# A change to a kernel

A Trainium2 kernel in Tile for eight cores. Each change is traced through the code before it is run; then its result is given, and at the end why.

## The inputs

From the reference program:

~~~python
kernel_name = 'mk_flamingo_gated_d1_seqx_r8_c1f298'
~~~

The reference program's inputs, by name, type and shape, before any split over the cores:

~~~text
x: bfloat16 [32, 64, 256]
ctx_2048: bfloat16 [32, 64, 256]
g_xattn: bfloat16 [1]
g_ffn: bfloat16 [1]
L0_xattn_Wq: bfloat16 [256, 256]
L0_xattn_bq: bfloat16 [256]
L0_xattn_Wkv: bfloat16 [256, 512]
L0_xattn_bkv: bfloat16 [512]
L0_xattn_Wp: bfloat16 [256, 256]
L0_xattn_bp: bfloat16 [256]
L0_ffn_router_weight: bfloat16 [8, 256]
L0_ffn_gate_up_proj: bfloat16 [8, 352, 256]
L0_ffn_down_proj: bfloat16 [8, 256, 176]
L0_ffn_sh_gate_w: bfloat16 [704, 256]
L0_ffn_sh_up_w: bfloat16 [704, 256]
L0_ffn_sh_down_w: bfloat16 [256, 704]
L0_ffn_shared_gate_w: bfloat16 [1, 256]
~~~

## The kernel

This version passes the check below.

~~~python
import numpy as np
import concourse.bass as bass
from concourse import mybir
from concourse.kernels.custom_comms.mesh import tile_mesh_allgather_device, tile_mesh_alltoall_device
AF = mybir.ActivationFunctionType
ALU = mybir.AluOpType
AX = mybir.AxisListType
ENG = mybir.EngineType
F32 = mybir.dt.float32
F16 = mybir.dt.float16
BF = mybir.dt.bfloat16
GROUPS = [list(range(8))]
CORE = ("core_a", "core_b", "hbm")
MAGIC = 12582912.0
NT = 16
LEAD = 7
def input_shard_spec():
    return {
        "L0_xattn_Wq": (None, CORE),
        "L0_xattn_bq": (CORE,),
    }
def kernel(tc, ins, outs):
    nc = tc.nc
    x = ins["x"][:, :, :].rearrange("b s d -> (b s) d")
    ctx = ins["ctx_2048"][:, :, :].rearrange("b s d -> (b s) d")
    out = outs[0][:, :, :].rearrange("b s d -> (b s) d")
    Wq, bq = ins["L0_xattn_Wq"], ins["L0_xattn_bq"]
    Wkv, bkv = ins["L0_xattn_Wkv"], ins["L0_xattn_bkv"]
    Wp, bp = ins["L0_xattn_Wp"], ins["L0_xattn_bp"]
    rw, gup, dwn = ins["L0_ffn_router_weight"], ins["L0_ffn_gate_up_proj"], ins["L0_ffn_down_proj"]
    sg, su, sd = ins["L0_ffn_sh_gate_w"], ins["L0_ffn_sh_up_w"], ins["L0_ffn_sh_down_w"]
    sgw = ins["L0_ffn_shared_gate_w"]
    pid = nc.partition_id()
    cst_np = np.zeros((128, 257), np.float32)
    cst_np[:, 0:128] = np.eye(128)
    for h in range(2):
        for d in range(16):
            cst_np[h * 16 + d, 128 + h * 32 + d] = 1.0
    cst_np[64:, 256] = 255.0
    cst_d = nc.inline_tensor(cst_np, name="cst_c")
    dd = nc.dram_tensor("down_cols", [256, 2176], BF)
    with (
        tc.sbuf_pool(name="const", bufs=1) as cp,
        tc.sbuf_pool(name="work", bufs=2) as wp,
        tc.sbuf_pool(name="epool", bufs=11) as ep,
        tc.psum_pool(name="ps1", bufs=2) as ps1,
        tc.psum_pool(name="ps2", bufs=3) as ps2,
        tc.psum_pool(name="ps3", bufs=1) as ps3,
    ):
        ctxT = cp.tile([128, 2, 2048], BF, name="ctxT")
        xT = cp.tile([128, 2, 2048], BF, name="xT")
        sqT = cp.tile([128, 2, 2048], BF, name="sqT")
        wkv = cp.tile([128, 2, 64], BF, name="wkv")
        bkv_s = cp.tile([128, 64], BF, name="bkv_s")
        wq = cp.tile([128, 2, 32], BF, name="wq")
        cst = cp.tile([128, 257], F32, name="cst")
        bqb = cp.tile([128, 32], BF, name="bqb")
        gts = cp.tile([128, 2], BF, name="gts")
        bpb = cp.tile([128, 256], BF, name="bpb")
        wps = cp.tile([128, 2, 256], BF, name="wps")
        rws = cp.tile([9, 256], BF, name="rws")
        xown = cp.tile([128, 2, 256], BF, name="xown")
        wgT = cp.tile([128, 2, 2112], BF, name="wgT")
        wuT = cp.tile([128, 2, 2112], BF, name="wuT")
        dT = cp.tile([128, 17, 256], BF, name="dT")
        ident = cst[:, 0:128]
        nc.vector.memset(bkv_s[:], 0.0)
        def tr(eng, dst, src, r0, r1):
            eng.dma_start_transpose(out=dst[:, :, r0:r1], in_=src[r0:r1, :])
        tbl = cp.tile([1, 1], F32, name="tbl")
        nc.vector.memset(tbl[:], 0.0)
        xh = cp.tile([128, 2, 256], BF, name="xh")
        tr(nc.sync, ctxT, ctx, 0, 512)
        with nc.allow_non_contiguous_dma(reason="column slices of the kv weights"):
            for p in range(2):
                nc.scalar.dma_start(
                    out=wkv[:, :, p * 32 : p * 32 + 32],
                    in_=Wkv[:, bass.ds(pid * 32 + p * 256, 32)].rearrange("(k p) n -> p k n", p=128),
                )
            nc.scalar.dma_start(
                out=bkv_s[0:1, :],
                in_=bkv[:].rearrange("(p n) -> p n", p=2)[:, bass.ds(pid * 32, 32)].unsqueeze(0),
            )
        nc.scalar.activation(tbl[:], tbl[:], AF.Sqrt)
        nc.gpsimd.dma_start(out=wq[:], in_=Wq[:, :].rearrange("(k p) n -> p k n", p=128))
        nc.gpsimd.dma_start(out=xh[:], in_=x[0:256, :].rearrange("(t p) d -> p t d", p=128))
        nc.gpsimd.dma_start(out=cst[:], in_=cst_d[:, :])
        nc.gpsimd.dma_start(out=bqb[:], in_=bq[:].partition_broadcast(128))
        tr(nc.sync, xT, x, 0, 256)
        tr(nc.sync, ctxT, ctx, 512, 1024)
        tr(nc.sync, ctxT, ctx, 1024, 1536)
        tr(nc.sync, ctxT, ctx, 1536, 2048)
        tr(nc.sync, xT, x, 256, 1024)
        tr(nc.sync, xT, x, 1024, 2048)
        nc.sync.dma_start(out=gts[:, 0:1], in_=ins["g_xattn"][:].partition_broadcast(128))
        nc.sync.dma_start(out=gts[:, 1:2], in_=ins["g_ffn"][:].partition_broadcast(128))
        nc.sync.dma_start(out=rws[0:8, :], in_=rw[:, :])
        nc.sync.dma_start(out=rws[8:9, :], in_=sgw[:, :])
        nc.sync.dma_start(out=bpb[:], in_=bp[:].partition_broadcast(128))
        nc.sync.dma_start(out=wps[:], in_=Wp[:, :].rearrange("(k p) n -> p k n", p=128))
        for g in range(2):
            nc.sync.dma_start(out=xown[:, g, :], in_=x[bass.ds(pid * 128 + g * 1024, 128), :])
        nc.sync.dma_start(
            out=dd[:, 0:1408].rearrange("h (e i) -> h e i", e=8), in_=dwn[:, :, :].rearrange("e h i -> h e i")
        )
        nc.sync.dma_start(out=dd[:, 1408:2112], in_=sd[:, :])
        nc.sync.dma_start(out=dd[:, 2112:2176], in_=sd[:, 0:64])
        for e in range(8):
            nc.sync.dma_start_transpose(out=wgT[:, :, e * 176 : (e + 1) * 176], in_=gup[e, 0:176, :])
            nc.sync.dma_start_transpose(out=wuT[:, :, e * 176 : (e + 1) * 176], in_=gup[e, 176:352, :])
        nc.sync.dma_start_transpose(out=wgT[:, :, 1408:2112], in_=sg[:, :])
        nc.sync.dma_start_transpose(out=wuT[:, :, 1408:2112], in_=su[:, :])
        nc.sync.dma_start_transpose(out=dT[:], in_=dd[:, :])
        zer = cp.tile([128, 512], BF, name="zer")
        nc.vector.memset(zer[:], 0.0)
        sel0 = cp.tile([128, 128], BF, name="sel0")
        nc.vector.memset(sel0[:], 0.0)
        nc.vector.memset(sel0[0:1, :], 1.0)
        ones32 = cp.tile([32, 128], F32, name="ones32")
        nc.vector.memset(ones32[:], 1.0)
        o256 = cp.tile([128, 128], BF, name="o256")
        nc.vector.memset(o256[:], 1.0 / 256.0)
        k1024 = cp.tile([128, 1], F16, name="k1024")
        nc.vector.memset(k1024[:], 1024.0)
        one16 = cp.tile([128, 1], BF, name="one16")
        nc.vector.memset(one16[:], 1.0 / 256.0)
        mhalf = cp.tile([128, NT], F32, name="mhalf")
        nc.vector.memset(mhalf[:], -0.5)
        Kn = cp.tile([128, NT, 2, 64], BF, name="Kn")
        Qn = cp.tile([128, NT, 2, 64], BF, name="Qn")
        nc.gpsimd.memset(Kn[:, :, :, 50:64], 0.0)
        nc.gpsimd.memset(Kn[:, :, :, 48:50], 1.0)
        nc.gpsimd.memset(Qn[:, :, :, 48:64], 0.0)
        Vst = cp.tile([128, NT, 128], F16, name="Vst")
        nc.gpsimd.memset(Vst[:, :, 64:128], 1.0)
        for h in range(2):
            nc.gpsimd.memset(Vst[:, :, h * 32 + 16 : h * 32 + 32], 0.0)
        identb = cp.tile([128, 128], BF, name="identb")
        bq4 = cp.tile([128, 32], F32, name="bq4")
        wc = cp.tile([128, 2, 32], F32, name="wc")
        wch = cp.tile([128, 2, 2, 33], BF, name="wch")
        cms = cp.tile([128, 32], F32, name="cms")
        nc.vector.memset(wch[:, 0, :, 32:33], 1.0 / 256.0)
        nc.vector.memset(wch[:, 1, :, 32:33], 0.0)
        KT = cp.tile([128, 2048], BF, name="KT")
        ks = cp.tile([128, NT, 64], F32, name="ks")
        rs = cp.tile([128, NT], F32, name="rs")
        qs = cp.tile([128, NT, 34], F32, name="qs")
        QT1 = cp.tile([128, 2048], BF, name="QT1")
        QT2 = cp.tile([128, 2048], BF, name="QT2")
        svc = cp.tile([128, 2], F32, name="svc")
        vof = cp.tile([128, 1], F32, name="vof")
        tg = cp.tile([128, 2], F32, name="tg")
        rwT = cp.tile([128, 2, 9], F32, name="rwT")
        osend = [cp.tile([128, 8, 18], F32, name=f"osend{g}") for g in range(2)]
        orecv = [cp.tile([128, 8, 18], F32, name=f"orecv{g}") for g in range(2)]
        def quant(src, dst, n, order, name, te):
            sh = [128, n, 2, 16]
            lo_at, hi2_at = (16, 32) if order == "k" else (32, 16)
            am, sc, ri = (cp.tile([128, n, 2], F32, name=f"{v}{name}") for v in ("am", "sc", "ri"))
            qi, qh = (cp.tile(sh, F32, name=f"{v}{name}") for v in ("qi", "qh"))
            nc.vector.tensor_reduce(am[:], src, AX.X, ALU.max, apply_absolute_value=True)
            yield
            nc.vector.tensor_scalar(sc[:], am[:], 1.0 / 127.0, 1e-8, ALU.mult, ALU.max)
            yield
            nc.vector.reciprocal(ri[:], sc[:])
            yield
            te.tensor_tensor(qi[:], src, ri[:].unsqueeze(3).to_broadcast(sh), ALU.mult)
            yield
            nc.vector.tensor_scalar(qi[:], qi[:], MAGIC, MAGIC + 127.0, ALU.add, ALU.min)
            yield
            nc.vector.tensor_scalar(qi[:], qi[:], MAGIC - 127.0, MAGIC, ALU.max, ALU.subtract)
            yield
            hi = dst[:, :, :, 0:16]
            scb = sc[:].unsqueeze(3).to_broadcast(sh)
            if te is nc.vector:
                nc.vector.tensor_tensor(hi, qi[:], scb, ALU.mult)
            te.tensor_tensor(qh[:], qi[:], scb, ALU.mult)
            yield
            if te is not nc.vector:
                nc.scalar.copy(hi, qh[:])
                yield
            te.tensor_tensor(dst[:, :, :, lo_at : lo_at + 16], qh[:], hi, ALU.subtract)
            nc.scalar.copy(dst[:, :, :, hi2_at : hi2_at + 16], hi)
            yield
        def run(*gens, steps=None):
            gens = list(gens)
            n = 0
            while gens and (steps is None or n < steps):
                for g in list(gens):
                    try:
                        next(g)
                    except StopIteration:
                        gens.remove(g)
                n += 1
        V = {}
        def k_proj(q):
            pool, tag = (ps1, "s1") if q < 2 else (ps2, "s2")
            kv = pool.tile([128, 4, 64], F32, tag=tag, name="kvp")
            for j in range(4):
                t = q * 4 + j
                for k in range(2):
                    nc.tensor.matmul(
                        kv[:, j, :], ctxT[:, k, t * 128 : (t + 1) * 128], wkv[:, k, :], start=(k == 0), stop=False
                    )
                nc.tensor.matmul(kv[:, j, :], sel0[:], bkv_s[:], start=False, stop=True)
            nc.scalar.copy(ks[:, q * 4 : q * 4 + 4, :], kv[:])
        def k_quant(q):
            src = ks[:, q * 4 : q * 4 + 4, 0:32].rearrange("p t (h d) -> p t h d", h=2)
            return quant(src, Kn[:, q * 4 : q * 4 + 4, :, :], 4, "k", f"k{q}", nc.vector)
        def k_trans(q):
            tp = ps2.tile([128, 512], BF, tag="s2", name="ktp")
            for j in range(4):
                nc.tensor.transpose(
                    tp[:, j * 128 : (j + 1) * 128], Kn[:, q * 4 + j, :, :].rearrange("p h c -> p (h c)"), identb[:]
                )
            nc.scalar.copy(KT[:, q * 512 : (q + 1) * 512], tp[:])
        def squares(t0, n):
            c = slice(t0 * 128, (t0 + n) * 128)
            if t0 == 2:
                nc.gpsimd.tensor_tensor(sqT[:, :, c], xT[:, :, c], xT[:, :, c], ALU.mult)
            else:
                nc.scalar.activation(sqT[:, :, c], xT[:, :, c], AF.Square)
        def q_proj(t0, n):
            qp = ps2.tile([128, n, 34], F32, tag="s2", name="qp")
            for j in range(n):
                c = slice((t0 + j) * 128, (t0 + j + 1) * 128)
                for k in range(2):
                    for s in range(2):
                        nc.tensor.matmul(
                            qp[:, j, 0:33],
                            xT[:, k, c],
                            wch[:, s, k, :],
                            start=(k == 0 and s == 0),
                            stop=(k == 1 and s == 1),
                        )
            for j in range(n):
                c = slice((t0 + j) * 128, (t0 + j + 1) * 128)
                for k in range(2):
                    nc.tensor.matmul(qp[:, j, 33:34], sqT[:, k, c], one16[:], start=(k == 0), stop=(k == 1))
            nc.scalar.copy(qs[:, t0 : t0 + n, :], qp[:])
        def q_norm(t0, n):
            te = nc.gpsimd
            sl = slice(t0, t0 + n)
            m2 = cp.tile([128, n], F32, name=f"m2{t0}")
            v = cp.tile([128, n], F32, name=f"v{t0}")
            mean = qs[:, sl, 32]
            te.tensor_tensor(m2[:], mean, mean, ALU.mult)
            te.tensor_tensor(v[:], qs[:, sl, 33], m2[:], ALU.subtract)
            te.tensor_scalar(v[:], v[:], 0.0, 1e-5, ALU.max, ALU.add)
            nc.scalar.activation(m2[:], v[:], AF.Sqrt)
            yield
            nc.vector.reciprocal(rs[:, sl], m2[:])
            q = cp.tile([128, n, 32], F32, name=f"qn{t0}")
            te.tensor_tensor(q[:], qs[:, sl, 0:32], rs[:, sl].unsqueeze(2).to_broadcast([128, n, 32]), ALU.mult)
            te.tensor_tensor(q[:], q[:], bq4[:].unsqueeze(1).to_broadcast([128, n, 32]), ALU.add)
            yield
            src = q[:].rearrange("p t (h d) -> p t h d", h=2)
            yield from quant(src, Qn[:, sl, :, :], n, "q", f"q{t0}", te)
        def q_stats():
            st = cp.tile([128, 2, 6], F32, name="qst")
            mv = cp.tile([128, 2, 2], F32, name="qmv")
            nc.vector.bn_stats(st[:, 0, :], xh[:, 0, :])
            yield
            nc.vector.bn_stats(st[:, 1, :], xh[:, 1, :])
            yield
            for j in range(2):
                nc.vector.bn_aggr(mv[:, j, :], st[:, j, :])
            yield
            ve = cp.tile([128, 2], F32, name="qve")
            nc.vector.tensor_scalar(ve[:], mv[:, :, 1], 1e-5, None, ALU.add)
            nc.gpsimd.tensor_tensor(rs[:, 0:2], ve[:], mhalf[:, 0:2], ALU.pow)
            yield
        def q_weights(cm):
            nc.vector.tensor_copy(cms[:], cm[:])
            yield
            nc.vector.tensor_tensor(wc[:], wq[:], cms[:].unsqueeze(1).to_broadcast([128, 2, 32]), ALU.subtract)
            yield
            nc.vector.tensor_scalar(wc[:], wc[:], 0.25, None, ALU.mult)
            yield
            nc.vector.tensor_copy(wch[:, 0, :, 0:32], wc[:])
            yield
            nc.vector.tensor_tensor(wch[:, 1, :, 0:32], wc[:], wch[:, 0, :, 0:32], ALU.subtract)
            yield
        def q_first():
            qp = ps2.tile([128, 2, 32], F32, tag="s2", name="qp0")
            for j in range(2):
                c = slice(j * 128, (j + 1) * 128)
                for k in range(2):
                    for w in range(2):
                        nc.tensor.matmul(
                            qp[:, j, :],
                            xT[:, k, c],
                            wch[:, w, k, 0:32],
                            start=(k == 0 and w == 0),
                            stop=(k == 1 and w == 1),
                        )
            q = cp.tile([128, 2, 32], F32, name="qn0")
            V["q0"] = (qp, q)
        def q_first_quant():
            qp, q = V["q0"]
            for j in range(2):
                nc.vector.scalar_tensor_tensor(q[:, j, :], qp[:, j, :], rs[:, j : j + 1], bq4[:], ALU.mult, ALU.add)
            yield
            src = q[:].rearrange("p t (h d) -> p t h d", h=2)
            yield from quant(src, Qn[:, 0:2, :, :], 2, "q", "q0", nc.vector)
        def q_trans(t0, n):
            tp = ps2.tile([128, n * 128], BF, tag="s2", name="qtp")
            for j in range(n):
                nc.tensor.transpose(
                    tp[:, j * 128 : (j + 1) * 128], Qn[:, t0 + j, :, :].rearrange("p h c -> p (h c)"), identb[:]
                )
            nc.scalar.copy(QT1[:, t0 * 128 : (t0 + n) * 128], tp[:])
        def v_scale(part):
            if part == 0:
                V["vam"] = vam = cp.tile([128, 32], F32, name="vam")
                nc.vector.tensor_reduce(
                    vam[:], ks[:, :, 32:64].rearrange("p t c -> p c t"), AX.X, ALU.max, apply_absolute_value=True
                )
                return
            vam = V["vam"]
            vp = ps3.tile([128, 512], F32, tag="acc", name="vp")
            nc.tensor.transpose(vp[0:32, 0:128], vam[:], ident)
            V["vp"] = vp
        def v_bcast(part):
            if part == 1:
                vp2 = ps3.tile([128, 512], F32, tag="acc", name="vp2")
                nc.tensor.matmul(vp2[:, 0:32], ones32[:], V["dg"][:], start=True, stop=True)
                nc.tensor.matmul(vp2[:, 32:33], cst[0:32, 128:256], V["sv"][:], start=True, stop=True)
                V["rvb"] = rvb = cp.tile([128, 33], F32, name="rvb")
                nc.scalar.copy(rvb[:], vp2[:, 0:33])
                return
            V["sv"] = sv = cp.tile([32, 1], F32, name="sv")
            nc.vector.tensor_reduce(sv[:], V["vp"][0:32, 0:128], AX.X, ALU.max)
            nc.vector.tensor_scalar(sv[:], sv[:], 1.0 / 127.0, 1e-8, ALU.mult, ALU.max)
            rv = cp.tile([32, 1], F32, name="rv")
            nc.vector.reciprocal(rv[:], sv[:])
            dg = cp.tile([32, 32], F32, name="dg")
            nc.vector.tensor_scalar(dg[:], cst[0:32, 0:32], rv[:], None, ALU.mult)
            V["dg"] = dg
        def v_scaled():
            rvb = V["rvb"]
            vq = cp.tile([128, NT, 32], F32, name="vq")
            nc.gpsimd.tensor_tensor(
                vq[:], ks[:, :, 32:64], rvb[:, 0:32].unsqueeze(1).to_broadcast([128, NT, 32]), ALU.mult
            )
            nc.gpsimd.tensor_tensor(svc[:, 0:1], rvb[:, 32:33], cst[:, 256:257], ALU.add)
            nc.gpsimd.tensor_scalar(svc[:, 1:2], rvb[:, 32:33], -1.0, 0.0, ALU.mult, ALU.add)
            V["vq"] = vq
        def v_round():
            vq = V["vq"]
            nc.vector.tensor_scalar(vq[:], vq[:], MAGIC, MAGIC + 127.0, ALU.add, ALU.min)
            for h in range(2):
                nc.vector.tensor_scalar(
                    Vst[:, :, h * 32 : h * 32 + 16],
                    vq[:, :, h * 16 : h * 16 + 16],
                    MAGIC - 127.0,
                    MAGIC,
                    ALU.max,
                    ALU.subtract,
                )
        def v_sum():
            vsp = ps3.tile([128, 512], F32, tag="acc", name="vsp")
            for t in range(NT):
                nc.tensor.matmul(vsp[:, 0:1], Vst[:, t, :], k1024[:], start=(t == 0), stop=(t == NT - 1))
            nc.scalar.activation(vof[:], vsp[:, 0:1], AF.Identity, scale=svc[:, 1:2])
        mp, nm, Et, Rt, acc, accs = {}, {}, {}, {}, {}, {}
        S1 = {}
        def scores(i):
            t, kc = i // 4, i % 4
            S1[i] = s = ps1.tile([128, 2, 512], F32, tag="s1", name="s1")
            for h in range(2):
                nc.tensor.matmul(
                    s[:, h, :],
                    QT1[64 * h : 64 * h + 64, t * 128 : (t + 1) * 128],
                    KT[64 * h : 64 * h + 64, kc * 512 : (kc + 1) * 512],
                    start=True,
                    stop=True,
                )
        def row_max(i):
            t, kc = i // 4, i % 4
            if kc == 0:
                mp[t] = wp.tile([128, 4, 2], F32, name="mp")
            nc.vector.tensor_reduce(mp[t][:, kc, :], S1[i][:], AX.X, ALU.max)
            if kc == 3:
                nm[t] = wp.tile([128, 2], F32, name="nm")
                nc.vector.tensor_reduce(nm[t][:], mp[t][:].rearrange("p k h -> p h k"), AX.X, ALU.max, negate=True)
        def neg_max(t):
            nc.gpsimd.tensor_copy(Qn[:, t, :, 48:49], nm[t][:].unsqueeze(2))
            nc.gpsimd.tensor_tensor(Qn[:, t, :, 49:50], nm[t][:].unsqueeze(2), Qn[:, t, :, 48:49], ALU.subtract)
        def q2_trans(t):
            tp = ps3.tile([128, 128], BF, tag="acc", name="q2p")
            nc.tensor.transpose(tp[:], Qn[:, t, :, :].rearrange("p h c -> p (h c)"), identb[:])
            nc.scalar.copy(QT2[:, t * 128 : (t + 1) * 128], tp[:])
        def scores_t(j):
            tj, kj = j // 4, j % 4
            Et[j] = ep.tile([128, 2, 4, 128], F16, name="E")
            s2 = [ps2.tile([128, 4, 128], F32, tag="s2", name="s2") for _ in range(2)]
            for a in range(4):
                kt = kj * 4 + a
                for h in range(2):
                    nc.tensor.matmul(
                        s2[h][:, a, :],
                        KT[64 * h : 64 * h + 64, kt * 128 : (kt + 1) * 128],
                        QT2[64 * h : 64 * h + 64, tj * 128 : (tj + 1) * 128],
                        start=True,
                        stop=True,
                    )
            for h in range(2):
                nc.scalar.activation(Et[j][:, h, :, :], s2[h][:], AF.Exp)
            Rt[j] = ep.tile([128, 2, 4, 128], F16, name="R")
            eng = nc.vector if j >= 57 else nc.gpsimd
            eng.tensor_scalar(
                Rt[j][:].rearrange("p h a q -> p (h a q)"),
                Et[j][:].rearrange("p h a q -> p (h a q)"),
                255.0,
                1024.0,
                ALU.mult,
                ALU.add,
            )
        def values(js):
            for j in js:
                tj, kj = j // 4, j % 4
                if kj == 0:
                    acc[tj] = ps3.tile([128, 128], F32, tag="acc", name="acc")
                for a in range(4):
                    kt = kj * 4 + a
                    for m in range(4):
                        src = (Rt if m < 2 else Et)[j][:, m % 2, a, :]
                        nc.tensor.matmul(
                            acc[tj][32 * m : 32 * m + 32, :],
                            Vst[:, kt, 32 * m : 32 * m + 32],
                            src,
                            start=(kt == 0),
                            stop=(kt == NT - 1),
                            skip_group_check=True,
                        )
        def drain(t):
            accs[t] = wp.tile([128, 128], F32, name="accs")
            nc.scalar.activation(accs[t][:], acc[t][:], AF.Identity, bias=vof[:], scale=svc[:, 0:1])
        def out_trans(t):
            pool, tag = (ps3, "acc") if t < 13 else (ps2, "s2")
            op = pool.tile([128, 128], F32, tag=tag, name="op")
            nc.tensor.transpose(op[:], accs[t][:], ident)
            accs[t] = op
        def out_send(t):
            op4 = accs[t][:].rearrange("p (g c) -> p g c", c=32)
            o = osend[t // 8]
            nc.scalar.copy(o[:, t % 8, 0:16].bitcast(BF).rearrange("p (h d) -> p h d", h=2), op4[:, 0:2, 0:16])
            nc.scalar.copy(o[:, t % 8, 16:18], op4[:, 2:4, 0])
        def exchange(g):
            tile_mesh_alltoall_device(tc, orecv[g][:], osend[g][:], replica_groups=GROUPS)
        F = [{}, {}]
        def f_bias(g):
            F[g]["xb"] = xb = cp.tile([128, 256], F32, name=f"xb{g}")
            nc.vector.scalar_tensor_tensor(xb[:], bpb[:], tg[:, 0:1], xown[:, g, :], ALU.mult, ALU.add)
        def f_onorm(g):
            rz = wp.tile([128, 8, 2], F32, name="rz")
            F[g]["on"] = on = wp.tile([128, 8, 32], BF, name="on")
            nc.vector.reciprocal(rz[:], orecv[g][:, :, 16:18])
            nc.vector.tensor_tensor(
                on[:].rearrange("p r (h d) -> p r h d", h=2),
                orecv[g][:, :, 0:16].bitcast(BF).rearrange("p r (h d) -> p r h d", h=2),
                rz[:].unsqueeze(3).to_broadcast([128, 8, 2, 16]),
                ALU.mult,
            )
        def f_proj(g):
            on = F[g]["on"]
            tp = ps1.tile([128, 2, 128], BF, tag="s1", name="otp")
            for k in range(2):
                nc.tensor.transpose(
                    tp[:, k, :], on[:].rearrange("p r c -> p (r c)")[:, k * 128 : (k + 1) * 128], identb[:]
                )
            oT = wp.tile([128, 2, 128], BF, name="oT")
            nc.vector.tensor_copy(oT[:], tp[:])
            F[g]["oT"] = oT
        def f_resid(g):
            oT = F[g]["oT"]
            y = ps1.tile([128, 256], F32, tag="s1", name="y")
            for k in range(2):
                nc.tensor.matmul(y[:], oT[:, k, :], wps[:, k, :], start=(k == 0), stop=(k == 1))
            F[g]["x1"] = x1 = cp.tile([128, 256], F32, name=f"x1{g}")
            nc.vector.scalar_tensor_tensor(x1[:], y[:], tg[:, 0:1], F[g]["xb"][:], ALU.mult, ALU.add)
            st2 = wp.tile([128, 6], F32, name="st2")
            F[g]["mv2"] = mv2 = wp.tile([128, 2], F32, name="mv2")
            nc.vector.bn_stats(st2[:], x1[:])
            nc.vector.bn_aggr(mv2[:], st2[:])
            ve = wp.tile([128, 1], F32, name="ve")
            nc.vector.tensor_scalar(ve[:], mv2[:, 1:2], 1e-5, None, ALU.add)
            F[g]["rstd"] = rstd = wp.tile([128, 1], F32, name="rstd")
            nc.gpsimd.tensor_tensor(rstd[:], ve[:], mhalf[:, 0:1], ALU.pow)
        def f_norm(g):
            xc = wp.tile([128, 256], F32, name="xc")
            nc.vector.tensor_scalar(xc[:], F[g]["x1"][:], F[g]["mv2"][:, 0:1], F[g]["rstd"][:], ALU.subtract, ALU.mult)
            xp = ps1.tile([128, 2, 128], F32, tag="s1", name="xp")
            for k in range(2):
                nc.tensor.transpose(xp[:, k, :], xc[:, k * 128 : (k + 1) * 128], ident)
            F[g]["xnT"] = xnT = cp.tile([128, 2, 128], BF, name=f"xnT{g}")
            F[g]["xf"] = xf = wp.tile([128, 2, 128], F32, name="xf")
            nc.scalar.copy(xnT[:], xp[:])
            nc.vector.tensor_copy(xf[:], xp[:])
        def f_route(g):
            xf = F[g]["xf"]
            lg = ps1.tile([128, 9], F32, tag="s1", name="lg")
            for k in range(2):
                nc.tensor.matmul(lg[:], xf[:, k, :], rwT[:, k, :], start=(k == 0), stop=(k == 1))
            F[g]["ls"] = ls = wp.tile([128, 9], F32, name="ls")
            nc.vector.tensor_copy(ls[:], lg[:])
            F[g]["m8"] = m8 = wp.tile([128, 8], F32, name="m8")
            nc.vector.max(m8[:], ls[:, 0:8])
            td2 = wp.tile([128, 2], F32, name="td2")
            nc.vector.tensor_tensor(td2[:, 0:1], m8[:, 0:1], m8[:, 1:2], ALU.subtract)
            nc.vector.tensor_copy(td2[:, 1:2], ls[:, 8:9])
            F[g]["th"] = th = wp.tile([128, 2], F32, name="th")
            nc.scalar.activation(th[:], td2[:], AF.Tanh, scale=0.5)
        def f_combine(g):
            ls, m8, th = F[g]["ls"], F[g]["m8"], F[g]["th"]
            u2 = wp.tile([128, 1], F32, name="u2")
            nc.vector.tensor_scalar(u2[:], th[:, 0:1], -0.5, 0.5, ALU.mult, ALU.add)
            F[g]["cb"] = cb = cp.tile([128, 9], F32, name=f"cb{g}")
            c2 = wp.tile([128, 8], F32, name="c2")
            nc.vector.tensor_scalar(cb[:, 0:8], ls[:, 0:8], m8[:, 1:2], u2[:], ALU.is_ge, ALU.mult)
            nc.vector.tensor_scalar(c2[:], ls[:, 0:8], m8[:, 0:1], th[:, 0:1], ALU.is_ge, ALU.mult)
            nc.vector.tensor_tensor(cb[:, 0:8], cb[:, 0:8], c2[:], ALU.add)
            nc.vector.tensor_scalar(cb[:, 8:9], th[:, 1:2], 0.5, 0.5, ALU.mult, ALU.add)
        def f_gates(g, b):
            G = ps1.tile([128, 2, 512], F32, tag="s1", name="G")
            for u, w in ((0, wgT), (1, wuT)):
                for k in range(2):
                    nc.tensor.matmul(
                        G[:, u, 0:352],
                        F[g]["xnT"][:, k, :],
                        w[:, k, b * 352 : (b + 1) * 352],
                        start=(k == 0),
                        stop=(k == 1),
                    )
            F[g]["G", b] = G
        def f_act(g, b):
            if b == 0:
                F[g]["hN"] = cp.tile([128, 2176], BF, name=f"hN{g}")
                F[g]["hT"] = cp.tile([128, 17, 128], BF, name=f"hT{g}")
            G, hN, cb = F[g]["G", b], F[g]["hN"], F[g]["cb"]
            sl = wp.tile([128, 352], BF, name="sl")
            nc.scalar.activation(sl[:], G[:, 0, 0:352], AF.Silu)
            for q in range(2) if b < 4 else (0,):
                e, w = (2 * b + q, 176) if b < 4 else (8, 352)
                nc.vector.scalar_tensor_tensor(
                    hN[:, b * 352 + q * 176 : b * 352 + q * 176 + w],
                    sl[:, q * 176 : q * 176 + w],
                    cb[:, e : e + 1],
                    G[:, 1, q * 176 : q * 176 + w],
                    ALU.mult,
                    ALU.mult,
                )
        CH = [(0, 2), (2, 3), (5, 3), (8, 3), (11, 2), (13, 3), (16, 1)]
        def f_htrans(g, n):
            c0, m = CH[n]
            pr = 128 if c0 < 16 else 64
            tp = ps2.tile([128, 4, 128], BF, tag="s2", name="htp")
            for c in range(m):
                nc.tensor.transpose(tp[0:pr, c, :], F[g]["hN"][:, (c0 + c) * 128 : (c0 + c) * 128 + pr], identb[:])
            nc.scalar.copy(F[g]["hT"][0:pr, c0 : c0 + m, :], tp[0:pr, 0:m, :])
        def f_down(g, n):
            c0, m = CH[n]
            pr = 128 if c0 < 16 else 64
            if n == 0:
                F[g]["z"] = ps3.tile([128, 256], F32, tag="acc", name="z")
            for c in range(c0, c0 + m):
                nc.tensor.matmul(
                    F[g]["z"][:], F[g]["hT"][0:pr, c, :], dT[0:pr, c, :], start=(c == 0), stop=(c == 16)
                )
        def f_experts(g):
            f_gates(g, 0)
            for b in range(9):
                if b < 6:
                    f_act(g, b)
                    if b + 1 < 6:
                        f_gates(g, b + 1)
                if 1 <= b < 8:
                    f_htrans(g, b - 1) if b < 6 else None
                if b == 6:
                    f_htrans(g, 5)
                    f_htrans(g, 6)
                if 2 <= b:
                    f_down(g, b - 2)
        def f_store(g):
            fo = cp.tile([128, 256], BF, name=f"fo{g}")
            nc.vector.scalar_tensor_tensor(fo[:], F[g]["z"][:], tg[:, 1:2], F[g]["x1"][:], ALU.mult, ALU.add)
            fa = cp.tile([128, 8, 256], BF, name=f"fa{g}")
            tile_mesh_allgather_device(tc, fa[:], fo[:], "R p f -> S p R f", replica_groups=GROUPS)
            nc.sync.dma_start(
                out=out[g * 1024 : (g + 1) * 1024, :].rearrange("(r p) d -> p r d", p=128), in_=fa[:]
            )
        with tc.manual_schedule(engines={ENG.PE, ENG.Activation, ENG.DVE, ENG.Pool}):
            wz = ps2.tile([128, 512], F32, tag="s2", name="wz")
            for _ in range(8):
                nc.tensor.matmul(wz[:], zer[:, 0:128], zer[:], start=True, stop=True)
            cm = ps3.tile([128, 32], F32, tag="acc", name="cm")
            for k in range(2):
                nc.tensor.matmul(cm[:], o256[:], wq[:, k, :], start=(k == 0), stop=(k == 1))
            run(q_weights(cm), q_stats())
            nc.gpsimd.tensor_copy(identb[:], ident)
            nc.vector.tensor_scalar(bq4[:], bqb[:], 0.25, None, ALU.mult)
            kq = [k_quant(q) for q in range(4)]
            k_proj(0)
            q_first()
            k_proj(1)
            k_proj(2)
            qq0 = q_first_quant()
            run(kq[0], steps=2)
            run(kq[0], qq0)
            k_trans(0)
            q_trans(0, 2)
            k_proj(3)
            scores(0)
            squares(2, 6)
            run(kq[1], kq[2])
            k_trans(1)
            scores(1)
            k_trans(2)
            q_proj(2, 6)
            row_max(0)
            run(kq[3], steps=5)
            qq1 = q_norm(2, 6)
            run(qq1, steps=1)
            row_max(1)
            scores(2)
            run(kq[3])
            k_trans(3)
            squares(8, 8)
            run(qq1, steps=1)
            row_max(2)
            scores(3)
            run(qq1, steps=4)
            q_proj(8, 8)
            qq2 = q_norm(8, 8)
            run(qq2, steps=1)
            row_max(3)
            pv_at = {4 * t + 15: t for t in range(14)}
            pv_at.update({69: 14, 72: 15})
            drain_at = {4 * t + 16: t for t in range(14)}
            drain_at.update({70: 14, 73: 15})
            op_at = {4 * t + 17: t for t in range(14)}
            op_at.update({71: 14, 73: 15})
            for i in range(4, 74):
                if i in drain_at:
                    drain(drain_at[i])
                if i == 8:
                    q_trans(2, 6)
                if i < 64:
                    scores(i)
                if i >= 4 and i % 4 == 0 and (i - 4) // 4 < NT:
                    neg_max((i - 4) // 4)
                if i in pv_at:
                    t = pv_at[i]
                    values(range(4 * t, 4 * t + 4))
                if i in op_at:
                    out_trans(op_at[i])
                    out_send(op_at[i])
                    if op_at[i] % 8 == 7:
                        exchange(op_at[i] // 8)
                if i < 64:
                    row_max(i)
                if i >= 6 and i % 4 == 2 and (i - 6) // 4 < NT:
                    q2_trans((i - 6) // 4)
                if i == 4:
                    run(qq1, steps=3)
                    run(qq2, steps=1)
                if i == 5:
                    run(qq1)
                    v_scale(0)
                    nc.scalar.activation(tg[:], gts[:], AF.Tanh)
                if i == 7:
                    v_scale(1)
                    run(qq2, steps=4)
                    v_bcast(0)
                if i == 9:
                    run(qq2, steps=3)
                    v_bcast(1)
                    v_scaled()
                if i == 11:
                    run(qq2)
                    v_round()
                if i == 13:
                    v_sum()
                if i == 24:
                    q_trans(8, 8)
                if i == 28:
                    rp = ps2.tile([128, 2, 16], BF, tag="s2", name="rp")
                    for k in range(2):
                        nc.tensor.transpose(rp[:, k, 0:9], rws[:, k * 128 : (k + 1) * 128], identb[0:9, 0:9])
                    nc.vector.tensor_copy(rwT[:], rp[:, :, 0:9])
                if 0 <= i - LEAD < 64:
                    scores_t(i - LEAD)
                if i == 62:
                    f_onorm(0)
                if i == 64:
                    f_bias(0)
                    f_proj(0)
                if i == 65:
                    f_resid(0)
                if i == 66:
                    f_norm(0)
                if i == 67:
                    f_route(0)
                if i == 68:
                    f_combine(0)
                    f_bias(1)
            f_experts(0)
            f_store(0)
            f_onorm(1)
            f_proj(1)
            f_resid(1)
            f_norm(1)
            f_route(1)
            f_combine(1)
            f_experts(1)
            f_store(1)
~~~

## The check

Each version is built for the chip and then run in the instruction-level simulator with its race detector on. The run must end, and the outputs must be finite and agree with the reference within bounds. A version can fail by a data race, a semaphore race, a deadlock, NaN or inf, wrong values, a read of memory that it has not written, or a refusal by the build. The simulator fills memory that was never written with NaN and refuses most reads of bytes that still belong to an earlier tile. Tile gives a tile its slot at its first write; tiles of one tag take their slots in the order in which the code first writes them, while other ready work may be reordered; a deadlock over slots is found when the kernel is built.

## Change 1, to the kernel above

~~~diff
--- before.py
+++ after.py
@@ -437,7 +437,10 @@
                         )
         def drain(t):
             accs[t] = wp.tile([128, 128], F32, name="accs")
-            nc.scalar.activation(accs[t][:], acc[t][:], AF.Identity, bias=vof[:], scale=svc[:, 0:1])
+            if t < 13:
+                nc.scalar.activation(accs[t][:], acc[t][:], AF.Identity, bias=vof[:], scale=svc[:, 0:1])
+            else:
+                nc.vector.tensor_scalar(accs[t][:], acc[t][:], svc[:, 0:1], vof[:], ALU.mult, ALU.add)
         def out_trans(t):
             pool, tag = (ps3, "acc") if t < 13 else (ps2, "s2")
             op = pool.tile([128, 128], F32, tag=tag, name="op")
@@ -446,8 +449,9 @@
         def out_send(t):
             op4 = accs[t][:].rearrange("p (g c) -> p g c", c=32)
             o = osend[t // 8]
-            nc.scalar.copy(o[:, t % 8, 0:16].bitcast(BF).rearrange("p (h d) -> p h d", h=2), op4[:, 0:2, 0:16])
-            nc.scalar.copy(o[:, t % 8, 16:18], op4[:, 2:4, 0])
+            copy = nc.scalar.copy if t < 13 else nc.vector.tensor_copy
+            copy(o[:, t % 8, 0:16].bitcast(BF).rearrange("p (h d) -> p h d", h=2), op4[:, 0:2, 0:16])
+            copy(o[:, t % 8, 16:18], op4[:, 2:4, 0])
         def exchange(g):
             tile_mesh_alltoall_device(tc, orecv[g][:], osend[g][:], replica_groups=GROUPS)
         F = [{}, {}]
@@ -636,33 +640,23 @@
             qq2 = q_norm(8, 8)
             run(qq2, steps=1)
             row_max(3)
-            pv_at = {4 * t + 15: t for t in range(14)}
-            pv_at.update({69: 14, 72: 15})
-            drain_at = {4 * t + 16: t for t in range(14)}
-            drain_at.update({70: 14, 73: 15})
-            op_at = {4 * t + 17: t for t in range(14)}
-            op_at.update({71: 14, 73: 15})
-            for i in range(4, 74):
-                if i in drain_at:
-                    drain(drain_at[i])
+            pv_at, drain_at, op_at = {}, {}, {}
+            for t in range(NT):
+                p = {13: 66, 14: 68, 15: 70}.get(t, 4 * t + 15)
+                pv_at[p] = [4 * t, 4 * t + 1]
+                pv_at[p + 1] = [4 * t + 2, 4 * t + 3]
+                drain_at[p + 1] = t
+                op_at[{13: 68, 14: 70, 15: 71}.get(t, p + 3)] = t
+            q2_at = {4 * t + 5: t for t in range(NT)}
+            for i in range(4, 72):
                 if i == 8:
                     q_trans(2, 6)
                 if i < 64:
                     scores(i)
                 if i >= 4 and i % 4 == 0 and (i - 4) // 4 < NT:
                     neg_max((i - 4) // 4)
-                if i in pv_at:
-                    t = pv_at[i]
-                    values(range(4 * t, 4 * t + 4))
-                if i in op_at:
-                    out_trans(op_at[i])
-                    out_send(op_at[i])
-                    if op_at[i] % 8 == 7:
-                        exchange(op_at[i] // 8)
                 if i < 64:
                     row_max(i)
-                if i >= 6 and i % 4 == 2 and (i - 6) // 4 < NT:
-                    q2_trans((i - 6) // 4)
                 if i == 4:
                     run(qq1, steps=3)
                     run(qq2, steps=1)
@@ -692,20 +686,29 @@
                     nc.vector.tensor_copy(rwT[:], rp[:, :, 0:9])
                 if 0 <= i - LEAD < 64:
                     scores_t(i - LEAD)
+                if i in pv_at:
+                    values(pv_at[i])
+                if i in drain_at:
+                    drain(drain_at[i])
+                if i in q2_at:
+                    q2_trans(q2_at[i])
+                if i in op_at:
+                    out_trans(op_at[i])
+                    out_send(op_at[i])
+                    if op_at[i] % 8 == 7:
+                        exchange(op_at[i] // 8)
                 if i == 62:
                     f_onorm(0)
-                if i == 64:
                     f_bias(0)
+                    f_bias(1)
+                if i == 65:
                     f_proj(0)
-                if i == 65:
+                if i == 67:
                     f_resid(0)
-                if i == 66:
+                if i == 70:
                     f_norm(0)
-                if i == 67:
-                    f_route(0)
-                if i == 68:
-                    f_combine(0)
-                    f_bias(1)
+            f_route(0)
+            f_combine(0)
             f_experts(0)
             f_store(0)
             f_onorm(1)
~~~

### Trace

1. Hunks in order.
 - `drain`: for t ≥ 13 the copy out of `acc[t]` (pool ps3, tag "acc") into `accs[t]` moves from ScalarE to VectorE, with `svc[:, 0:1]` and `vof[:]` as scalars.
 - `out_send`: for t ≥ 13 the two copies from `op` into `osend[1]` move to `nc.vector.tensor_copy`.
 - Loop tables: `pv_at` now maps to half batches of two `j`; `drain_at`, `op_at` and `q2_at` are new; the range ends at 71 instead of 73.
 - Loop head: drain, values, out_trans/out_send/exchange and q2_trans are removed from their old places.
 - Loop tail: after `scores_t` come values, drain, q2_trans, then out_trans/out_send/exchange.
 - FFN prologue of group 0: `f_bias(0)` and `f_bias(1)` at 62, `f_proj` at 65, `f_resid` at 67, `f_norm` at 70; `f_route` and `f_combine` follow the loop.

2. VectorE drain. Is `tensor_scalar` legal with one fp32 PSUM tensor and two `[128,1]` pointer scalars? `svc` and `vof` are both F32, so the shared-dtype rule for pointer scalars holds. There is one PSUM tensor input, and the output is SBUF F32. The formula `acc*svc + vof` equals Identity with scale and bias. `svc[:, 0:1]` is written in `v_scaled` (i = 9) and `vof` in `v_sum` (i = 13), long before t = 13. Closed.

3. VectorE `out_send`. Source `op` is F32 PSUM and the destination is an SBUF bf16 view of 16 elements held in the first 8 fp32 columns of each `osend` range. The expression is the one passed to `nc.scalar.copy` for t < 13, and the cast on write is an ordinary copy. The second copy takes `op4[:, 2:4, 0]`, shape [128, 2], into columns 16:18. Shapes agree. Closed.

4. Tables by hand.
 - t = 0: p = 15, so values {0,1} at 15, values {2,3} at 16, drain at 16, op at 18.
 - t = 7: p = 43, values 43 and 44, drain 44, op 46, exchange(0) at 46.
 - t = 12: no override, p = 4·12+15 = 63. Values {48,49} at 63, {50,51} at 64, drain 64, op at p+3 = 66.
 - t = 13: p = 66. Values {52,53} at 66, {54,55} at 67, drain 67, op 68.
 - t = 14: p = 68. Values 68 and 69, drain 69, op 70.
 - t = 15: p = 70. Values 70 and 71, drain 71, op 71.
 No key collides: pv keys end ..., 63, 64, 66, 67, 68, 69, 70, 71. The range ends at 71, so all are reached.

5. E and R readiness. `scores_t(j)` runs at i = j+7. Values {0,1} at 15 need j = 1 at i = 8. Values {62,63} at 71 need j = 63 at i = 70. All tiles are written first. Eleven slots in ep: tile j+11 is first written at i = j+18. For j = 4t the read is at 4t+15 against reuse at 4t+18; for j = 4t+3 it is 4t+16 against 4t+21. In the tail j = 52 is read at 66 and its slot is wanted by j = 63 at 70. Closed.

6. QT2. `neg_max(t)` is at i = 4t+4 and `q2_trans(t)` at 4t+5, while `scores_t(4t)` is at 4t+7. For t = 15 these are 64, 65 and 67. The write precedes the read. Closed.

7. The single slot of ps3. `tc.psum_pool(name="ps3", bufs=1)`, tag "acc", serves `vp`, `vp2`, `vsp`, `q2p`, `acc[t]`, `op` for t < 13, and `z`. An `acc[t]` tile now lives across two iterations, from its first matmul at p to its drain at p+1. Does anything else first write this tag between those two points?
 - Early part: `q2_trans(0)` at 5; `vp` at 7, read by `v_bcast(0)` at 7; `vp2` at 9, copied at once, then `q2_trans(1)` at the end of 9; `vsp` at 13, read there, then `q2_trans(2)`. Each is consumed before the next write.
 - Middle, t = 5: acc at 35 and 36, drain(5) at 36, `q2_trans(8)` at 37, op(5) at 38, acc[6] at 39. Residues mod 4 are 3, 0, 1, 2, so nothing falls between p and p+1. Closed for the regular part.

8. The tail does not keep those residues. The values of t = 13 start at 66, and op(12) is at 66. Which comes first inside iteration 66? The body reads `if i in pv_at: values(pv_at[i])`, then drain, then q2, then `if i in op_at: out_trans(op_at[i])`. Values come first. In `values([52, 53])`, j = 52 has kj = 0, so `acc[13]` is created and takes the only slot at its first matmul. Its accumulation is incomplete: `stop=(kt == NT - 1)` is true only at j = 55.

9. Next in the same iteration, `out_trans(12)` evaluates `pool, tag = (ps3, "acc") if t < 13 else (ps2, "s2")`. With 12 < 13 it chooses ps3, and `nc.tensor.transpose(op[:], accs[t][:], ident)` is the first write of that tile. It needs the slot of `acc[13]`.

10. When is that slot released? Only after every accessor of `acc[13]`: the matmuls of `values([54, 55])` and `drain(13)`, both in iteration 67. PE is listed in `tc.manual_schedule(engines={ENG.PE, ENG.Activation, ENG.DVE, ENG.Pool})`, so could those matmuls be moved ahead of the transpose? The PE stream is held to the written order there, and the transpose stands ahead of the j = 54 matmuls. The transpose waits for the release, the release waits for those matmuls, and they sit behind the transpose. Even if the queue were reordered, first writes of one tag follow code order, and the remaining matmuls belong to a tile already holding the slot; the held order is what closes the cycle.

11. Does the earlier version avoid this? There the whole of values(13) was at 67, drain(13) at 68 and op(12) at 65, so no op fell inside an open acc. For t = 13 to 15 in the new tail, op comes from ps2 "s2": op(14) at 70 sits between the halves of acc[15] harmlessly. Only t = 12 falls on the wrong side of the `t < 13` threshold.

12. Remaining places. ps1 "s1" after 63: `otp` at 65, `y` at 67 and `xp` at 70 are each read within their own function. `z` is written in `f_experts(0)` after drain(15) at 71. `f_onorm(0)` at 62 follows exchange(0) at 46. `f_bias` needs `tg` (i = 5) and loaded inputs only. `wp` tiles `accs` have two slots: accs[14] at 69 reuses that of accs[12], whose last read is the op(12) transpose at 66. No further fault.

13. Weighing: the cycle in steps 8 to 10 follows from table values and one-slot capacity and does not depend on timing. It should be met when slots are assigned during the build, before any simulated value exists. The forecast is a deadlock over the "acc" slot of ps3 at iteration 66, between `op` of t = 12 and the unfinished `acc[13]`.

Verdict before the run: it deadlocks (chance of passing: 3 in 100).

### Result

The version deadlocked.

~~~text
concourse.bass_interp.DeadlockException: Deadlock detected!
Tile op_2890 (needed by I-2891, InstMatmult from kernel.py::447) is waiting for a slot of tag 'acc' of pool 'ps3' (bufs=1); all of that tag's slots are held by acc_2857.
If the tiles on a line above must be live at the same time, raise bufs= for their tag or give some of them another tag.
Core 0, ins I-2892, InstTensorCopy from kernel.py::453 deadlocked waiting for instruction I-2891, InstMatmult from kernel.py::447 to complete in instruction I-2892
Core 0, ins I-2893, InstTensorCopy from kernel.py::454 deadlocked waiting for instruction I-2891, InstMatmult from kernel.py::447 to complete in instruction I-2893
Core 0, ins I-2893, InstTensorCopy from kernel.py::454 deadlocked waiting for instruction I-2892, InstTensorCopy from kernel.py::453 to start in instruction I-2893
Core 0, ins I-2897, InstMatmult from kernel.py::402 deadlocked waiting for instruction I-2891, InstMatmult from kernel.py::447 to start in instruction I-2897
Core 0, ins I-2898, InstMatmult from kernel.py::402 deadlocked waiting for instruction I-2897, InstMatmult from kernel.py::402 to start in instruction I-2898
Core 0, ins I-2899, InstMatmult from kernel.py::402 deadlocked waiting for instruction I-2897, InstMatmult from kernel.py::402 to start in instruction I-2899
Core 0, ins I-2900, InstMatmult from kernel.py::402 deadlocked waiting for instruction I-2899, InstMatmult fro
~~~

## Trying a fix

Steps 8 to 10 found it: op_2890 is `op` of t = 12, first written by I-2891 (line 447), and acc_2857 is `acc[13]`. I-2892 and I-2893 (lines 453, 454) are its copies; I-2897 (line 402) is a `scores_t` matmul queued behind. The message is cut.

~~~diff
--- before.py
+++ after.py
@@ -443,5 +443,5 @@
                 nc.vector.tensor_scalar(accs[t][:], acc[t][:], svc[:, 0:1], vof[:], ALU.mult, ALU.add)
         def out_trans(t):
-            pool, tag = (ps3, "acc") if t < 13 else (ps2, "s2")
+            pool, tag = (ps3, "acc") if t < 12 else (ps2, "s2")
             op = pool.tile([128, 128], F32, tag=tag, name="op")
             nc.tensor.transpose(op[:], accs[t][:], ident)
~~~

With `t < 12`, `op` of t = 12 uses tag "s2" of ps2, so nothing asks for the "acc" slot between the halves of `acc[13]`. Of the three "s2" slots at 66, two hold the score tiles of j = 59, whose Exp reads precede the `out_send(12)` copies on ScalarE; those copies free the third before later scores need it. A hidden fault in the moved FFN prologue remains the smaller risk. Chance of passing: 91 in 100.

The patched version passed the check.

The run confirms that moving `op` of t = 12 to tag "s2" of `ps2` removes the deadlock and that no second fault shows in this check; the patched version was not run on a chip. The patch cures the fault and keeps the split accumulation and the VectorE drains. It gives up one "s2" slot to that tile in iteration 66. Placing op(12) at 65 in `op_at` would also mend it by the tables, untested.

## Why change 1 failed

The deciding rule is that a tile gets its slot at its first write, as the stated check says, and keeps it until its last use, together with the held PE order of `tc.manual_schedule`. Before the change, `drain(12)` was at 64 and op(12) at 65, while all of values(13) ran at 67, so the same `t < 13` line never met an open `acc[13]`.

On a chip. The build stops while the instructions are being ordered, so no program exists and nothing reaches a chip.

The trace in hindsight. The forecast was right, and steps 8 to 10 decided it. Step 3 is false where it says "bf16 view of 16 elements held in the first 8 fp32 columns": `o[:, t % 8, 0:16].bitcast(BF)` is 32 bf16 elements over 16 fp32 columns, matching the 2 × 16 of `op4[:, 0:2, 0:16]`. Step 7's list of the tiles that tag "acc" of ps3 serves is incomplete: it leaves out `cm`, which is read before the loop. Step 11 is false where it says of the earlier version that "no op fell inside an open acc": there op(13) at 69 came after values(14) at 69 and before drain(14) at 70, and it did no harm because it took its slot from ps2. Step 1 calls `drain_at` and `op_at` new, but both names were there before and only their entries changed. None of these errors touched the finding. The message settles whether PE could run past the transpose: I-2897 waits for I-2891 to start. The patched version keeps the VectorE drains and copies for t ≥ 13, so the legality questions of steps 2 and 3 are settled for this check.

To carry over. When a change splits an accumulation over two loop iterations on a one-slot PSUM tag, list every first write of that tag between its first matmul and its drain, and recheck any threshold such as `t < 13` against the new iteration tables, especially the overridden tail entries. The same holds for any tile that stays open and for a tag with more slots: the fault is a first write that needs the open tile's slot and that the held order places ahead of an access which that tile still needs.
